# A change to a kernel

A Trainium2 kernel in raw Bass. Each change is traced through the code before it is run; then its result is given, and at the end why.

## The inputs

From the reference program:

~~~python
kernel_name = 'mk_prb_d1_jaxref_r8_c63ea5'
~~~

The reference program's inputs, by name, type and shape:

~~~text
L0_attn_x: float32 [4, 1024, 128]
L0_attn_W_attn: float32 [128, 384]
L0_attn_b_attn: float32 [384]
L0_attn_W_proj: float32 [128, 128]
L0_attn_b_proj: float32 [128]
L0_attn_score_gain: float32 []
L0_ffn_gate_w: float32 [128, 8]
L0_ffn_gate_b: float32 [8]
L0_ffn_w1: float32 [8, 128, 256]
L0_ffn_b1: float32 [8, 256]
L0_ffn_w2: float32 [8, 128, 256]
L0_ffn_b2: float32 [8, 256]
L0_ffn_wg: float32 [8, 256, 256]
L0_ffn_bg: float32 [8, 256]
L0_ffn_w3: float32 [8, 256, 128]
L0_ffn_b3: float32 [8, 128]
~~~

## The kernel

This version passes the check below. Parts that the changes do not touch are left out, as marked.

~~~python
from contextlib import ExitStack
import concourse.bass as bass
from concourse import mybir
F32 = mybir.dt.float32
BF16 = mybir.dt.bfloat16
I32 = mybir.dt.int32
ALU = mybir.AluOpType
ACT = mybir.ActivationFunctionType
AX = mybir.AxisListType.X
P = 128
LN_EPS = 1e-5
SMALL = 1e-6
HUGE = 1e30
TINY = 1e-37
HALF = 512
TERMS = ((0, 3, 0), (3, 5, 1), (5, 6, 2))
NK = 6
VW = 10
SUM_R, SUM_U = 8, 9
def wait(engine, semaphore, value):
    if isinstance(value, int) and value <= 0:
        return
    engine.wait_ge(semaphore, value)
def layer_kernel(nc, x, w_attn, b_attn, w_proj, b_proj, score_gain, gate_w, gate_b,
                 w1, b1, w2, b2, wg, bg, w3, b3, out):
    B, T, C = x.shape
    E, _, F = w1.shape
    H = 16
    D = C // H
    N = B * T
    NT = N // P
    TB = T // P
    assert C == P and D == 8 and F == 2 * P
    TOPK = 2
    NX = -(-(N * TOPK + E * (P - 1)) // P)
    NX += -NX % 4
    XW = C + 2
    NQ = B * H // 4
    CH = T // HALF
    STEPS = [(c, j) for c in range(CH) for j in range(TB) if P * j < HALF * (c + 1)]
    NS = len(STEPS)
    NH = 2 * NS
    LOW = [max(0, P * j - HALF * c) for c, j in STEPS]
    DIAG = [P * j >= HALF * c for c, j in STEPS]
    ND = 2 * sum(DIAG)
    masks_to = lambda y: y // NH * ND + sum(DIAG[z // 2] for z in range(y % NH + 1))
    PIECES, MCOLS = [], TB - 1
# ... lines 48 to 63 left out
    NP = len(PIECES)
    ENDS = [max(k for k in range(NS) if STEPS[k][0] == c) for c in range(CH)]
    LAST = [2 * max(k for k in range(NS) if STEPS[k][0] == c) + 1 for c in range(CH)]
    PLAN = ["V", "VA", "V", "VA", "V", "VA", "VA", "VA", "", "V", "", "", "V", "", "", "",
            "V", "VA", "V", "VA", "V", "VA", "VA", "VA"]
    PIECE_OF = [(h, e) for h in range(NH) for e in PLAN[h]]
    assert len(PIECE_OF) == NP
    R_POOL = {1, 3, 5, 7, 8, 10, 12, 14, 17, 19, 21, 23}
    RLAG, AVLAG = 2, 5
    NU, NW = 8, 8
    NSLOT, NPB = 5, 2
    QUAD_SLOTS = -(-4 * NS // NSLOT) * NSLOT
    slot_of = lambda n: n % (4 * NS) % NSLOT
    def slot_free(n):
        q, k = divmod(n, 4 * NS)
        v = q * QUAD_SLOTS + k - NSLOT
        return v // QUAD_SLOTS * 4 * NS + min(v % QUAD_SLOTS + 1, 4 * NS)
    def pieces_done(m, engine):
        q, k = divmod(m, NP)
        return q * sum(e == engine for _, e in PIECE_OF) + sum(e == engine for _, e in PIECE_OF[:k + 1])
    NE = B - 1
    MID = NQ // 2 - 1
    def by_pool(i, y):
        if isinstance(i, int) and (i == 0 and y < POOL_FROM or i > 0 and y < 0):
            return False
        return y % NH in R_POOL
    POOL_FROM = 2 * NH - 16
    DRAIN = ((0, 1), (2, 3), (4, 5))
    ROUTE_M, ROUTE_PLACES, ROUTE_STEPS = 13, 30, 33
    ctx = ExitStack()
    with ctx:
        def sb(name, shape, dt=F32):
            return ctx.enter_context(nc.sbuf_tensor(name, shape, dt))
        def sem(name):
            return ctx.enter_context(nc.semaphore(name))
        def dram(name, shape, dt=F32):
            return nc.dram_tensor(name, shape, dt, kind="Internal").ap()
        qk_d = dram("qk_stacked", [2, B * P, NK, T], BF16)
# ... lines 102 to 106 left out
        ys_d = dram("weighted_y", [N * TOPK + 4 * P, C])
        ident = sb("ident", [P, P])
        tri = sb("earlier", [P, P])
        ones = sb("ones", [P, P])
        causal = sb("causal", [P, P])
        usel = sb("usel", [P, VW])
        iota8 = sb("iota8", [P, E])
        iota_t = sb("iota_t", [P, NT])
        iota_x = sb("iota_x", [P, NX + 4])
        wa = sb("wa", [P, 3 * C])
        wgate = sb("wgate", [P, E])
        wp = sb("wp", [P, C])
        bq = sb("bq", [P, 1])
        bq_s = sb("bq_s", [P, 1])
        bv = sb("bv", [P, C])
        sel = sb("sel", [P, TB, C])
        bgate = sb("bgate", [P, E])
        bp = sb("bp", [P, C])
        gain = sb("gain", [P, 1])
        gsign = sb("gsign", [P, 4])
# ... lines 127 to 131 left out
        logit = sb("logit", [P, NT, E])
# ... lines 133 to 138 left out
        w12, wgs, w3s, b12, bgs, b3s = [weights.enter_context(nc.sbuf_tensor(name, shape, F32)) for name, shape in (
# ... lines 140 to 143 left out
        x_t = weights.enter_context(nc.sbuf_tensor("x_t", [P, NT, C], F32))
        qkf = x_t[:, :, :].rearrange("p n c -> p (n c)").rearrange("p (a s t) -> p a s t", a=2, s=2)
        early = weights.enter_context(ExitStack())
        xnb = [early.enter_context(nc.sbuf_tensor(f"xnb{i}", [P, TB, C], F32)) for i in range(2)]
        xnT = [early.enter_context(nc.sbuf_tensor(f"xnT{i}", [P, T], F32)) for i in range(2)]
        vb = [early.enter_context(nc.sbuf_tensor(f"vb{i}", [P, 4, TB, 4, VW], F32)) for i in range(2)]
        xnT_all = early.enter_context(nc.sbuf_tensor("xnT_all", [P, B, T], F32))
        early.close()
        parts = [weights.enter_context(nc.sbuf_tensor(f"parts{b}", [P, 2, 3, T], BF16)) for b in (0, 2)]
        weights.enter_context(nc.sbuf_tensor("rest_of_vb", [P, 2 * (TB * C + T + 4 * TB * 4 * VW) - 6 * T], F32))
        parts.append(weights.enter_context(nc.sbuf_tensor("parts3", [P, 2, 3, T], BF16)))
# ... lines 155 to 160 left out
        bank = [ctx.enter_context(nc.psum_tensor(f"bank{i}", [P, 2, HALF], F32)) for i in range(4)]
        c_pool, c_vec = sem("constants_pool"), sem("constants_vec")
        w_in, w_ffn = sem("small_weights_in"), sem("ffn_weights_in")
        x_in, w_late = [sem("x_in0"), sem("x_in1")], sem("late_weights_in")
        xn_ready = [sem("xn_ready_vec"), sem("xn_ready_pool")]
        s_gain = sem("gain_sign")
        ln_v, ln_s = sem("ln_vector"), sem("ln_sqrt")
        xnb_ready, tr_done, xnT_ready = sem("xnb_ready"), sem("xn_transposed"), sem("xnT_ready")
        xnT_kept = sem("xnT_kept")
        q_mm, k_mm, v_mm, g_mm = sem("q_mm"), sem("k_mm"), sem("v_mm"), sem("gate_mm")
        qk_f = sem("qk_float_ready")
        v_ev, lg_ev, k_mean, m_mm = sem("v_evacuated"), sem("logits_evacuated"), sem("k_mean"), sem("k_mean_mm")
        part_a, part_b = sem("part_rounded"), sem("second_part_rounded_vec")
        part_v, part_p = [[sem(f"{n}_{e}") for e in ("pool", "vec")] for n in ("part_rest", "last_part_rounded")]
        part_out = [sem(f"parts_stored{b}") for b in range(B)]
        v_out = [sem("v_stored0"), sem("v_stored1")]
        route, r_mm, r_exp = sem("route"), sem("route_mm"), sem("route_exp")
        z_out, row_end, xs_out = sem("xs_emptied"), sem("row_ends"), sem("xs_scattered")
        qk_in = [sem("quad_in0"), sem("quad_in1")]
# ... lines 180 to 195 left out
        B_POOL = 2
# ... lines 197 to 200 left out
        def tmp(name, shape, dt=F32):
            return phase.enter_context(nc.sbuf_tensor(name, shape, dt))
# ... lines 203 to 215 left out
        phase.enter_context(nc.sbuf_tensor("before_rest", [P, NU * 2 * HALF], F32))
# ... lines 217 to 220 left out
        U = [tmp(f"U{i}", [P, 2, HALF]) for i in range(NU)]
        W = [tmp(f"W{i}", [P, 2, HALF]) for i in range(NW)]
# ... lines 223 to 226 left out
        QS = [tmp(f"QS{i}", [P, 2, T], BF16) for i in range(2)]
        KS = [tmp(f"KS{i}", [P, 4, T], BF16) for i in range(2)]
        VS = [tmp(f"VS{i}", [P, TB, 4, VW]) for i in range(2)]
# ... lines 230 to 239 left out
        sg = [tmp(f"sg{i}", [P, F]) for i in range(2)]
        sT = [tmp(f"sT{i}", [P, 2, P]) for i in range(2)]
        mrow, sums, fw = tmp("mrow", [P, NE, H, TB]), tmp("sums", [P, 2, NE, P]), tmp("fw", [P, 3, NE * P])
        phase.close()
        x_v = x.rearrange("b (t p) c -> p (b t) c", p=P)
        out_v = out.rearrange("b (t p) c -> p (b t) c", p=P)
        flat = [bk[:, :, :].rearrange("p a n -> p (a n)") for bk in bank]
        row = lambda v: v.rearrange("(a n) -> a n", a=1)
        s_q = s_d.rearrange("k (q g) t -> q k g t", g=4)
        v_bias = bv[:, :].unsqueeze(1).to_broadcast([P, TB, C])
        qk_q = qk_d.rearrange("s (q hh r d) k t -> s q r (d k) hh t", hh=2, r=2, d=D)
        def rows_of(ap, n):
            return ap.to_broadcast([P, n])
        score = lambda n: bank[slot_of(n) // 2][:, slot_of(n) % 2, :]
        piece = lambda m: bank[2 + m % NPB][:, 1, :]
        def piece_sums(engine, bs, to, quads):
            for e in "VA":
                engine.wait_ge(p_used[e], pieces_done(NP * quads - 1, e))
            by_n = msum[:, :, :, :].rearrange("p (b q) g n -> p n b (q g)", b=B)
            for n in range(TB):
                if n == TB - 1:
                    engine.memset(to[:, :, :, n], 0.0).then_inc(m_row, 1)
                elif TB - 1 + n < MCOLS:
                    engine.tensor_tensor(to[:, :, :, n], by_n[:, n, bs, :], by_n[:, TB - 1 + n, bs, :], ALU.add).then_inc(m_row, 1)
                else:
                    engine.tensor_copy(to[:, :, :, n], by_n[:, n, bs, :]).then_inc(m_row, 1)
        rounds = [x for b in range(B + 1) for x in ((b, 0), (b - 1, 1)) if 0 <= x[0] < B and x[0] < B - 2 * x[1]]
        rounded = lambda b, n, s: 2 * rounds.index((b, n)) + 2 - s
        def take_off(engine, b, s, n):
            e, par = divmod(b, 2)
            if n == 0:
                engine.wait_ge(part_a, rounded(b, 0, s))
                if e:
                    engine.wait_ge(part_p[0], 2 * par + 2 - s)
                engine.tensor_tensor(rest[par][:, s, :], qkf[:, par, s, :], parts[b][:, s, 0, :], ALU.subtract).then_inc(part_v[e], 1)
            else:
                engine.wait_ge(part_b if e else part_a, 2 * par + 2 - s if e else rounded(b, 1, s))
                engine.wait_ge(part_v[e], 2 * par + 2 - s)
                engine.tensor_tensor(parts[b][:, s, 2, :], rest[par][:, s, :], parts[b][:, s, 1, :],
                                     ALU.subtract).then_inc(part_p[e], 1)
        def experts(engine, t):
            at = 4 * (t - 1) if not isinstance(t, int) or t else 0
            return nc.values_load_multi_w_load_instructions(
                te[0:1, at:at + 8] if isinstance(at, int) else te[0:1, bass.ds(at, 8)], engines=[engine],
                min_val=0, max_val=E - 1, skip_runtime_bounds_check_because="te is a minimum with E - 1")[1]
        block = ctx.enter_context(nc.Block())
        @block.sync
        def _(sp):
# ... lines 288 to 292 left out
            for k in range(4):
                sp.dma_start(empty_rows[:, :, k, :], xt4[:, k:k + 1, :].to_broadcast([P, NX // 4, XW])).then_inc(z_out, 16)
            with sp.Fori(0, B // 2) as i:
                for par in range(2):
                    sp.wait_ge(v_ev, i * 2 + par + 3)
                    for hq in range(4):
                        sp.dma_start(v_d[i * 8 + par * 4 + hq].rearrange("p t n -> p (t n)"),
                                     vb[par][:, hq].rearrange("p t g n -> p (t g n)")).then_inc(v_out[par], 16)
            def load_quad(q, par):
                for r in range(2):
                    rows = slice(64 * r, 64 * r + NK * D)
                    sp.dma_start(QS[par][rows, :, :], qk_q[0, q, r]).then_inc(qk_in[par], 16)
                    sp.dma_start(KS[par][rows, r::2, :], qk_q[1, q, r]).then_inc(qk_in[par], 16)
                sp.dma_start(VS[par][:, :, :, :].rearrange("p t g n -> p t (g n)"), v_d[q]).then_inc(qk_in[par], 16)
            def store_quad(q, i, par):
                sp.wait_ge(acc_ev, (q + 1) * CH)
                for k, at in enumerate((SUM_R, SUM_U)):
                    sp.dma_start(s_q[q, k], yq[par][at::32, :, :].rearrange("g c n -> g (c n)")).then_inc(s_out[par], 16)
                for g in range(4):
                    sp.dma_start(y_d[q * 4 + g], yq[par][32 * g:32 * g + D, :, :].rearrange("p c n -> p (c n)"),
                                 ).then_inc(y_out[par], 16)
            for b in range(B):
                of_b = parts[b]
                for n in range(3):
                    for s in (1, 0):
                        if n < 2:
                            wait(sp, *((part_a, rounded(b, n, s)) if n == 0 or b < B // 2 else (part_b, 2 * (b % 2) + 2 - s)))
                        else:
                            sp.wait_ge(part_p[b // 2], 2 * (b % 2) + 2 - s)
# ... lines 322 to 332 left out
            def next_quad(i, par):
                store_quad(i * 2 + par, i, par)
                sp.wait_ge(u_used, i * (2 * NH) + (par + 1) * NH)
                load_quad(i * 2 + (par + 2), par)
# ... lines 337 to 345 left out
            for to, v, n in ((b12[:, :, 0:F], b1, F), (b12[:, :, F:2 * F], b2, F), (bgs[:, :, :], bg, F), (b3s[:, :, :], b3, C)):
                sp.dma_start(to, v.rearrange("(a e) n -> a e n", a=1).to_broadcast([P, E, n])).then_inc(w_ffn, 16)
            with sp.Fori(1, MID - 1) as i:
                for par in range(2):
# ... lines 350 to 354 left out
            def ffn_sp(i, k):
                wait(sp, f["tx"], i - 3)
                sp.dma_start(xt[k][:, :], xs_t[i]).then_inc(fx[k], 16)
            for i in range(8):
                ffn_sp(i, i % 4)
            def load_y(b):
                sp.dma_start(yT[b][:, :], y_d[b * H:(b + 1) * H].rearrange("h d t -> (h d) t")).then_inc(y_in[b], 16)
            def ffn_tiles_sp(lo, hi):
                with sp.Fori(lo, hi) as t:
                    for k in range(4):
                        ffn_sp(t * 4 + k, k)
# ... lines 366 to 413 left out
            def store(lo, hi):
                sp.dma_start(out_v[:, lo:hi, :], xr[:, lo:hi, :]).then_inc(res_out, 16)
# ... lines 416 to 425 left out
        def _(pool):
            pool.memset(ident[:, :], 0.0).then_inc(c_pool, 1)
            pool.memset(tri[:, :], 0.0).then_inc(c_pool, 1)
            pool.memset(ones[:, :], 1.0).then_inc(c_pool, 1)
            pool.memset(sel[:, :, :], 0.0).then_inc(c_pool, 1)
            pool.memset(xt4[:, :, :], 0.0).then_inc(c_pool, 1)
# ... lines 432 to 451 left out
            with pool.Fori(0, B // 2) as i:
                at = bass.ds(i * 2 * TB + TB, TB)
                of_row = lambda k: lnw[:, k, at].unsqueeze(2).to_broadcast([P, TB, C])
                pool.tensor_tensor(xn[:, at, :], x_t[:, at, :], of_row(4), ALU.subtract).then_inc(xn_ready[1], 1)
                pool.wait_ge(xn_ready[1], i * 2 + 1)
                pool.tensor_tensor(xn[:, at, :], xn[:, at, :], of_row(3), ALU.mult).then_inc(xn_ready[1], 1)
            for par in range(2):
                pool.memset(QS[par][:, :, :], 0.0).then_inc(c_pool, 1)
# ... lines 460 to 464 left out
            pool.wait_ge(z_out, 16 * 4)
            pool.wait_ge(route, ROUTE_STEPS)
            for k in range(TOPK):
                wait(pool, xs_out, 16 * k * NT)
# ... lines 469 to 499 left out
            def x_and_bias(b):
                pool.wait_ge(x_again, 16)
                pool.wait_ge(w_late, 48)
                some = xr[:, b * TB:(b + 1) * TB, :]
                pool.tensor_tensor(some, some, bp[:, :].unsqueeze(1).to_broadcast([P, TB, C]), ALU.add).then_inc(res_x, 1)
            def times_scale(b):
                pool.wait_ge(y_in[b], 16)
                pool.wait_ge(sc_in[b], 16)
                pool.tensor_tensor(yT[b][:, :], yT[b][:, :], scale[b][:, :], ALU.mult).then_inc(yn_ready, 1)
# ... lines 509 to 523 left out
            pool.wait_ge(res_y, NE)
            for b in range(B_POOL):
                tiles = slice(b * TB, (b + 1) * TB)
                pool.wait_ge(gathered[b], 16 * TOPK)
                for k in range(TOPK):
                    wait(pool, res_p, b * TOPK + k)
                    pool.tensor_tensor(xr[:, tiles, :], xr[:, tiles, :], gat[:, k, tiles, :], ALU.add).then_inc(res_p, 1)
        @block.scalar
        def _(act):
            act.dma_start(wa[:, :], w_attn).then_inc(w_in, 16)
            act.dma_start(gain[:, :], rows_of(score_gain, 1)).then_inc(w_in, 16)
            act.dma_start(bq[:, :], b_attn[0:C].rearrange("(p a) -> p a", a=1)).then_inc(w_in, 16)
            act.dma_start(bv[:, :], rows_of(row(b_attn[2 * C:3 * C]), C)).then_inc(w_in, 16)
            act.dma_start(wgate[:, :], gate_w).then_inc(w_in, 16)
            act.dma_start(bgate[:, :], rows_of(row(gate_b), E)).then_inc(w_late, 16)
            act.dma_start(wp[:, :], w_proj).then_inc(w_late, 16)
            act.dma_start(bp[:, :], rows_of(row(b_proj), C)).then_inc(w_late, 16)
            act.wait_ge(ln_v, 3 * B + 1)
            act.activation(lnw[:, 1, :], lnw[:, 0, :], ACT.Sqrt).then_inc(ln_s, 1)
            act.wait_ge(w_in, 16 * 5)
            act.activation(gsign[:, 0:1], gain[:, :], ACT.Sign).then_inc(s_gain, 1)
            act.activation(gsign[:, 1:2], gain[:, :], ACT.Abs).then_inc(s_gain, 1)
            act.wait_ge(s_gain, 1)
            act.activation(bq_s[:, :], bq[:, :], ACT.Copy, scale=gsign[:, 0:1]).then_inc(s_gain, 1)
            act.wait_ge(s_gain, 3)
            with act.Fori(0, B // 2) as i:
                for par in range(2):
                    act.wait_ge(xn_ready[par], i * (1 + par) + (1 + par))
                    act.copy(xnb[par][:, :, :], xn[:, bass.ds(i * 2 * TB + par * TB, TB), :]).then_inc(xnb_ready, 1)
                for par in range(2):
                    act.wait_ge(tr_done, i * 2 + par + 1)
                    act.activation(xnT[par][:, :], flat[par], ACT.Identity,
                                   accum_out=ksum[:, bass.ds(i * 2 + par, 1)]).then_inc(xnT_ready, 1)
                for par in range(2):
                    act.wait_ge(g_mm, i * 2 + par + 1)
                    act.copy(logit[:, bass.ds(i * 2 * TB + par * TB, TB), :].rearrange("p t e -> p (t e)"),
                             bank[par][:, 0, 0:TB * E]).then_inc(lg_ev, 1)
                for par in range(2):
                    act.wait_ge(xnT_ready, i * 2 + par + 1)
                    act.copy(xnT_all[:, bass.ds(i * 2 + par, 1), :].rearrange("p a t -> p (a t)"),
                             xnT[par][:, :]).then_inc(xnT_kept, 1)
            for b, n in rounds:
                par = b % 2
                if (b, n) == (B - 1, 0):
                    act.wait_ge(route, ROUTE_PLACES)
                    act.activation(rs[:, 5, :], rs[:, 4, :], ACT.Exp).then_inc(r_exp, 1)
                if n == 0:
                    act.wait_ge(m_mm, b + 1)
                    act.activation(k_off[:, par:par + 1], bank[2][:, 0, 0:1], ACT.Copy, scale=-1.0 / T).then_inc(k_mean, 1)
                    act.wait_ge(k_mm, b + 1)
                    act.wait_ge(k_mean, b + 1)
                    act.activation(qkf[:, par, 1, :], flat[0], ACT.Identity, bias=k_off[:, par:par + 1]).then_inc(qk_f, 1)
                    act.wait_ge(q_mm, b + 1)
                    act.activation(qkf[:, par, 0, :], flat[1], ACT.Identity,
                                   scale=gsign[:, 0:1], bias=bq_s[:, 0:1]).then_inc(qk_f, 1)
                    for stored in v_out:
                        act.wait_ge(stored, 64 * min(b, B // 2) + 1)
                for s in (1, 0):
                    if n == 0:
                        act.wait_ge(qk_f, 2 * b + 4 - s)
                    else:
                        act.wait_ge(part_v[b // 2], 2 * par + 2 - s)
                    act.copy(parts[b][:, s, n, :], rest[par][:, s, :] if n else qkf[:, par, s, :]).then_inc(part_a, 1)
            act.wait_ge(route, ROUTE_STEPS)
            def attention_act(i, first, drain, xs=range(2 * NH)):
                for x in xs:
# ... lines 590 to 616 left out
                    if z % NH in LAST and not ((z < 0 and first) or (z >= 0 and drain)):
# ... lines 618 to 621 left out
                        if not (isinstance(q, int) and q < 2):
                            act.wait_ge(y_out[z // NH % 2], 64 * (i + z // NH // 2) + z // NH % 2)
                            act.wait_ge(s_out[z // NH % 2], 32 * (i + z // NH // 2) + z // NH % 2)
                        act.copy(yq[z // NH % 2][:, STEPS[z % NH // 2][0], :], bank[3][:, 0, :]).then_inc(acc_ev, 1)
            def msum_at(q, g, col):
                return msum[:, q, g, col:col + 1] if isinstance(q, int) else msum[:, bass.ds(q, 1), g, col]
# ... lines 628 to 630 left out
            def ffn_act(i, par, lo, hi):
                o = 1 - par
                if lo >= 0 and hi > 0:
                    act.wait_ge(f["tx"], i + 1)
                    wait(act, f["mx"], i - 1)
                    act.copy(xT[par][:, :], bank[0][:, 0, 0:P]).then_inc(f["cx"], 1)
                if lo >= 2 and hi > -2:
                    act.wait_ge(f["tz"], i - 1)
                    wait(act, f["mg"], i - 3)
                    act.copy(zT[par][:, :, :].rearrange("p a n -> p (a n)"), bank[1][:, 0, 0:F]).then_inc(f["cz"], 1)
                if lo >= 3 and hi > -3:
                    act.wait_ge(f["bg"], i - 2)
                    wait(act, f["ts"], i - 4)
                    act.activation(sg[o][:, :], gb[o][:, :], ACT.Silu).then_inc(f["sl"], 1)
                if lo >= 4 and hi > -4:
                    act.wait_ge(f["ts"], i - 3)
                    wait(act, f["my"], i - 5)
                    act.copy(sT[par][:, :, :].rearrange("p a n -> p (a n)"), bank[2][:, 0, 0:F]).then_inc(f["cs"], 1)
            for i in range(8):
                if i < len(DRAIN):
# ... lines 651 to 658 left out
            attention_act(MID, True, False)
            attention_act(MID + 1, False, True)
        @block.tensor
        def _(pe):
            pe.wait_ge(c_pool, 13)
            pe.wait_ge(w_in, 16 * 5)
            with pe.Fori(0, B // 2) as i:
                for par in range(2):
                    pe.wait_ge(xnb_ready, i * 2 + par + 1)
                    for t in range(TB):
                        last = pe.transpose(flat[par][:, t * P:(t + 1) * P], xnb[par][:, t, :], ident[:, :])
                    last.then_inc(tr_done, 1)
                for par in range(2):
                    pe.wait_ge(xnT_ready, i * 2 + par + 1)
                    for t in range(TB):
                        last = pe.matmul(bank[par][:, 0, t * E:(t + 1) * E], xnT[par][:, t * P:(t + 1) * P], wgate[:, :],
                                         start=True, stop=True)
                    last.then_inc(g_mm, 1)
                for par in range(2):
                    pe.wait_ge(v_ev, i * 2 + par + 1)
                    for t in range(TB):
                        last = pe.matmul(flat[2 + par][:, t * P:(t + 1) * P], xnT[par][:, t * P:(t + 1) * P],
                                         wa[:, 2 * C:3 * C], start=True, stop=True)
                    last.then_inc(v_mm, 1)
            def k_and_q(b):
                pe.wait_ge(xnT_kept, b + 1)
                for s, done in ((1, k_mm), (0, q_mm)):
                    pe.wait_ge(qk_f, b * 2 + 2 - s)
                    if s == 1:
                        pe.matmul(bank[2][:, 0, 0:1], wa[:, C:2 * C], ksum[:, bass.ds(b, 1)],
                                  start=True, stop=True).then_inc(m_mm, 1)
                    for c in range(CH):
                        last = pe.matmul(bank[1 - s][:, c, :], wa[:, s * C:(s + 1) * C],
                                         xnT_all[:, bass.ds(b, 1), c * HALF:(c + 1) * HALF].rearrange("p a t -> p (a t)"),
                                         start=True, stop=True)
                    last.then_inc(done, 1)
            pe.wait_ge(v_ev, B + 2)
            pe.wait_ge(lg_ev, B)
            k_and_q(0)
            k_and_q(1)
            pe.wait_ge(route, ROUTE_M)
            m_all = rt[4][:, :, :].rearrange("p t e -> p (t e)")
            pe.matmul(bank[3][:, 0, 0:NT * E], tri[:, :], m_all, start=True, stop=True).then_inc(r_mm, 1)
            pe.matmul(bank[3][:, 1, 0:NT * E], ones[:, :], m_all, start=True, stop=True).then_inc(r_mm, 1)
            with pe.Fori(2, B) as b:
                k_and_q(b)
            def attention_pe(i, first, drain, xs=range(2 * NH)):
                for x in xs:
                    par, h = divmod(x, NH)
                    if not drain:
                        c, j = STEPS[h // 2]
                        lo, p = LOW[h // 2], h % 2
                        if h == 0:
                            pe.wait_ge(qk_in[par], (i + 1) * (16 * 5))
                        for r in range(2):
                            wait(pe, w_done, i * (4 * NH) + slot_free(2 * x + r))
                            pe.matmul(score(2 * x + r)[:, 0:HALF - lo], KS[par][:, 2 * p + r, P * j:P * (j + 1)],
                                      QS[par][:, p, HALF * c + lo:HALF * (c + 1)], start=True, stop=True).then_inc(s_ready, 1)
                    for m, (at_h, e) in enumerate(PIECE_OF):
                        if not drain and at_h == h:
                            before = PIECE_OF[m - NPB][1]
                            wait(pe, p_used[before], i * pieces_done(2 * NP - 1, before)
                                 + pieces_done(par * NP + m - NPB, before))
                            at = 0
                            for g, n, k, w, _ in PIECES[m]:
                                last = pe.matmul(piece(m)[:, at:at + w], QS[par][:, g // 2, P * n:P * (n + 1)],
                                                 KS[par][:, g, k:k + w], start=True, stop=True)
                                at += w
                            last.then_inc(p_ready, 1)
                    y, z = x - AVLAG, x - AVLAG - 1
                    has_r = not ((y < 0 and first) or (y >= 0 and drain))
                    has_u = not ((z < 0 and first) or (z >= 0 and drain))
                    if has_r:
                        pe.wait_ge(r_ready[y % NW], i * (2 * NH // NW) + (y // NW + 1))
                    if has_u and z % NH not in LAST:
                        average(z, U[z % NU], True).then_inc(u_used, 1)
                    if has_r:
                        if STEPS[y % NH // 2][1] == 0 and y % 2 == 0:
                            wait(pe, acc_ev, i * (2 * CH) + (y // NH * CH + STEPS[y % NH // 2][0]))
                        average(y, W[y % NW], False).then_inc(r_used, 1)
                        if y % NH in LAST:
                            average(y, U[y % NU], True).then_inc(u_used, 1)
            def average(y, src, of_u):
                c, j = STEPS[y % NH // 2]
                lo = LOW[y % NH // 2]
                for r in range(2):
                    g = y % 2 * 2 + r
                    last = pe.matmul(bank[3][32 * g:32 * g + VW, 0, lo:HALF],
                                     usel[:, :] if of_u else VS[y // NH % 2][:, j, g, :], src[:, r, 0:HALF - lo],
                                     start=(j == 0 and not of_u), stop=(y % NH // 2 in ENDS and of_u),
                                     skip_group_check=True)
                return last
            pe.wait_ge(route, ROUTE_STEPS)
            pe.wait_ge(qk_f, 2 * B + 2)
            attention_pe(0, True, False)
# ... lines 754 to 806 left out
            def ffn_tiles_pe(lo, hi):
                with pe.Fori(lo, hi) as t:
                    es = experts(mybir.EngineType.PE, t)
                    for k in range(4):
                        ffn_pe(t * 4 + k, t, k, 9, 1, lambda back: es[k - back + 5])
# ... lines 812 to 849 left out
        def _(vec):
            vec.memset(usel[:, :], 0.0).then_inc(c_vec, 1)
            vec.memset(msum[:, :, :, :], 0.0).then_inc(c_vec, 1)
            for par in range(2):
                vec.memset(vb[par][:, :, :, :, :], 0.0).then_inc(c_vec, 1)
            vec.wait_ge(c_vec, 4)
            vec.memset(usel[:, SUM_U:SUM_U + 1], 1.0).then_inc(c_vec, 1)
            for par in range(2):
                vec.memset(vb[par][:, :, :, :, SUM_R], 1.0).then_inc(v_out[par], 1)
                vec.memset(gate_v[:, :], 0.0).then_inc(v_ev, 1)
                vec.wait_ge(v_ev, par + 1)
                vec.memset(rest[par][:, 0, 0:1], 0.0).then_inc(qk_f, 1)
            for n, stored in enumerate((y_out, s_out)):
                vec.memset(k_off[:, n:n + 1], 0.0).then_inc(stored[1], 1)
            with vec.Fori(0, B // 2) as i:
                for par in range(2):
# ... lines 866 to 875 left out
                    vec.wait_ge(ln_v, i * 6 + 3 * par + 2)
                    vec.tensor_copy(mv[:, bass.ds(first, TB), :], mvb[:, :, :]).then_inc(ln_v, 1)
            vec.wait_ge(ln_v, 3 * B)
            vec.tensor_scalar(lnw[:, 0, :], mv[:, :, 1], LN_EPS, None, ALU.add).then_inc(ln_v, 1)
            vec.wait_ge(ln_s, 1)
            vec.reciprocal(lnw[:, 2, :], lnw[:, 1, :]).then_inc(ln_v, 1)
            vec.wait_ge(ln_v, 3 * B + 2)
            vec.tensor_tensor(lnw[:, 3, :], lnw[:, 0, :], lnw[:, 2, :], ALU.mult).then_inc(ln_v, 1)
            vec.wait_ge(ln_v, 3 * B + 3)
            vec.tensor_tensor(lnw[:, 4, :], lnw[:, 3, :], lnw[:, 1, :], ALU.add).then_inc(ln_v, 1)
            vec.wait_ge(ln_v, 3 * B + 4)
            vec.reciprocal(lnw[:, 2, :], lnw[:, 4, :]).then_inc(ln_v, 1)
# ... lines 888 to 890 left out
            vec.tensor_copy(lnw[:, 4, :], mv[:, :, 0]).then_inc(ln_v, 1)
            vec.wait_ge(ln_v, 3 * B + 7)
            with vec.Fori(0, B // 2) as i:
                for t in range(TB):
                    at = bass.ds(i * 2 * TB + t, 1)
                    last = vec.tensor_scalar(xn[:, at, :].rearrange("p a c -> p (a c)"),
                                             x_t[:, at, :].rearrange("p a c -> p (a c)"),
                                             lnw[:, 4, at], lnw[:, 3, at], ALU.subtract, ALU.mult)
                last.then_inc(xn_ready[0], 1)
            vec.wait_ge(w_in, 16 * 5)
            with vec.Fori(0, B // 2) as i:
                for par in range(2):
                    vec.wait_ge(v_mm, i * 2 + par + 1)
                    vec.wait_ge(v_out[par], i * 64 + 1)
                    for hq in range(4):
                        heads = lambda ap: ap[:, :, hq * 4 * D:(hq + 1) * 4 * D].rearrange("p t (g d) -> p t g d", d=D)
                        last = vec.tensor_tensor(vb[par][:, hq, :, :, 0:D], heads(flat[2 + par].rearrange("p (t c) -> p t c", c=C)),
                                                 heads(v_bias), ALU.add)
                    last.then_inc(v_ev, 1)
            steps = [0]
            def chain(*instructions):
                steps[0] += 1
                instructions[-1].then_inc(route, 1)
                vec.wait_ge(route, steps[0])
            by_e = lambda v: v.unsqueeze(2).to_broadcast([P, NT, E])
            e_of = iota8[:, :].unsqueeze(1).to_broadcast([P, NT, E])
            vec.wait_ge(c_pool, 13)
            vec.wait_ge(lg_ev, B)
            vec.wait_ge(w_late, 48)
            chain(vec.tensor_tensor(logit[:, :, :], logit[:, :, :], bgate[:, :].unsqueeze(1).to_broadcast([P, NT, E]), ALU.add))
            chain(vec.tensor_reduce(rs[:, 0, :], logit[:, :, :], AX, ALU.max))
            chain(vec.tensor_tensor(rt[0][:, :, :], logit[:, :, :], by_e(rs[:, 0, :]), ALU.is_equal))
            chain(vec.tensor_tensor(rt[1][:, :, :], rt[0][:, :, :], e_of, ALU.mult))
            chain(vec.tensor_reduce(rs[:, 1, :], rt[1][:, :, :], AX, ALU.min))
            chain(vec.tensor_tensor(rt[2][:, :, :], e_of, by_e(rs[:, 1, :]), ALU.is_equal))
            chain(vec.scalar_tensor_tensor(rt[0][:, :, :], rt[2][:, :, :], -HUGE, logit[:, :, :], ALU.mult, ALU.add))
            chain(vec.tensor_reduce(rs[:, 2, :], rt[0][:, :, :], AX, ALU.max))
            chain(vec.tensor_tensor(rt[1][:, :, :], rt[0][:, :, :], by_e(rs[:, 2, :]), ALU.is_equal))
            chain(vec.tensor_tensor(rt[3][:, :, :], rt[1][:, :, :], e_of, ALU.mult))
            chain(vec.tensor_reduce(rs[:, 3, :], rt[3][:, :, :], AX, ALU.min))
            chain(vec.tensor_tensor(rt[5][:, :, :], e_of, by_e(rs[:, 3, :]), ALU.is_equal),
                  vec.tensor_tensor(rs[:, 4, :], rs[:, 2, :], rs[:, 0, :], ALU.subtract))
            chain(vec.tensor_tensor(rt[4][:, :, :], rt[2][:, :, :], rt[5][:, :, :], ALU.add))
            assert steps[0] == ROUTE_M, steps
            vec.wait_ge(r_mm, 2)
            total = bank[3][:, 1, 0:NT * E].rearrange("p (t e) -> p t e", e=E)
            chain(vec.tensor_copy(rt[0][:, :, :], total))
            a, b_ = rt[0], rt[1]
            k = 1
            while k < NT:
                chain(vec.tensor_copy(b_[:, 0:k, :], a[:, 0:k, :]),
                      vec.tensor_tensor(b_[:, k:, :], a[:, k:, :], a[:, 0:NT - k, :], ALU.add))
                a, b_, k = b_, a, 2 * k
            upto, free = a, b_
            rank = bank[3][:, 0, 0:NT * E].rearrange("p (t e) -> p t e", e=E)
            chain(vec.tensor_tensor(rc[:, :, :], upto[:, NT - 1, :].unsqueeze(2).to_broadcast([P, E, NT]),
                                    iota_t[:, :].unsqueeze(1).to_broadcast([P, E, NT]), ALU.is_gt),
                  vec.tensor_tensor(rt[3][:, :, :], rank, upto[:, :, :], ALU.add))
            chain(vec.tensor_reduce(rce[:, 0, :], rc[:, :, :], AX, ALU.add),
                  vec.tensor_tensor(free[:, :, :], rt[3][:, :, :], total, ALU.subtract))
            a, k = 0, 1
            for b_ in (1, 2, 3):
                chain(vec.tensor_copy(rce[:, b_, 0:k], rce[:, a, 0:k]),
                      vec.tensor_tensor(rce[:, b_, k:], rce[:, a, k:], rce[:, a, 0:E - k], ALU.add))
# ... lines 955 to 968 left out
            def parts_of(b):
                for s in (1, 0):
                    take_off(vec, b, s, 0)
                for s in (1, 0):
                    vec.wait_ge(part_v[1], 2 * (b % 2) + 2 - s)
                    vec.tensor_copy(parts[b][:, s, 1, :], rest[b % 2][:, s, :]).then_inc(part_b, 1)
                for s in (1, 0):
                    take_off(vec, b, s, 1)
# ... lines 977 to 984 left out
            def attention_vec(i, masks=0):
                def mask(x):
                    if 0 <= x < masks and DIAG[x % NH // 2]:
                        vec.wait_ge(w_done, i * (4 * NH) + 2 * (x + 1))
                        vec.tensor_tensor(W[x % NW][:, :, 0:P], W[x % NW][:, :, 0:P],
                                          causal[:, :].unsqueeze(1).to_broadcast([P, 2, P]), ALU.mult).then_inc(w_mask, 1)
                for x in range(2 * NH):
                    par, h = divmod(x, NH)
# ... lines 993 to 1021 left out
            def ffn_vec(i, t, k, lo, hi, expert):
                par, o = k % 2, 1 - k % 2
                at_6 = bass.ds(i - 6, 1) if not isinstance(i, int) else slice(i - 6, i - 5)
                if lo >= 1 and hi > -1:
                    e = expert(1)
                    vec.wait_ge(f["mx"], i)
                    vec.tensor_tensor(xb[o][:, :], bank[0][:, 1, :], b12[:, bass.ds(e, 1), :].rearrange("p a n -> p (a n)"),
                                      ALU.add).then_inc(f["bx"], 1)
                    vec.wait_ge(f["bx"], i)
                    wait(vec, f["tz"], i - 2)
                    vec.tensor_tensor(zb[o][:, :], xb[o][:, 0:F], xb[o][:, F:2 * F], ALU.mult).then_inc(f["z"], 1)
                if lo >= 3 and hi > -3:
# ... lines 1034 to 1036 left out
                    vec.tensor_tensor(gb[o][:, :], bank[1][:, 1, 0:F], bgs[:, bass.ds(e, 1), :].rearrange("p a n -> p (a n)"),
                                      ALU.add).then_inc(f["bg"], 1)
                if lo >= 6:
                    vec.wait_ge(f["by"], i - 5)
# ... lines 1041 to 1043 left out
                if lo >= 5 and hi > -5:
# ... lines 1045 to 1047 left out
                    vec.tensor_tensor(yb[k - 1][:, :], bank[2][:, 1, 0:C], b3s[:, bass.ds(e, 1), :].rearrange("p a n -> p (a n)"),
                                      ALU.add).then_inc(f["by"], 1)
            es = experts(mybir.EngineType.DVE, 0)
            for i in range(8):
                ffn_vec(i, i // 4, i % 4, i, 1, lambda back: es[i - back + 1])
            def ffn_tiles_vec(lo, hi):
                with vec.Fori(lo, hi) as t:
                    es = experts(mybir.EngineType.DVE, t)
                    for k in range(4):
                        ffn_vec(t * 4 + k, t, k, 9, 1, lambda back: es[k - back + 5])
            def scales(at, ms, sums, fw):
                vec.tensor_tensor(fw[:, 1, :], sums[:, 1, :], ms, ALU.add).then_inc(fin_v, 1)
                vec.wait_ge(fin_v, at + 1)
                vec.tensor_scalar(fw[:, 2, :], fw[:, 1, :], 2.0 / T, SMALL, ALU.mult, ALU.add).then_inc(fin_v, 1)
                vec.wait_ge(fin_v, at + 2)
                vec.scalar_tensor_tensor(fw[:, 1, :], fw[:, 2, :], gsign[:, 3:4], fw[:, 2, :], ALU.mult, ALU.mult).then_inc(fin_v, 1)
                vec.wait_ge(fin_v, at + 3)
                vec.tensor_tensor(fw[:, 2, :], fw[:, 1, :], fw[:, 1, :], ALU.mult).then_inc(fin_v, 1)
                vec.wait_ge(fin_v, at + 4)
                vec.scalar_tensor_tensor(fw[:, 1, :], fw[:, 2, :], SMALL, sums[:, 0, :], ALU.mult, ALU.add).then_inc(fin_v, 1)
                vec.wait_ge(fin_v, at + 5)
                vec.tensor_scalar(fw[:, 2, :], fw[:, 1, :], TINY, None, ALU.max).then_inc(fin_v, 1)
                vec.wait_ge(fin_v, at + 6)
                vec.reciprocal(fw[:, 0, :], fw[:, 2, :]).then_inc(fin_v, 1)
            es = experts(mybir.EngineType.DVE, 2)
# ... lines 1073 to 1082 left out
            for b in range(NE):
# ... lines 1084 to 1088 left out
                some = xr[:, b * TB:(b + 1) * TB, :]
                vec.tensor_tensor(some, flat[3].rearrange("p (t c) -> p t c", c=C), some, ALU.add).then_inc(res_y, 1)
            es = experts(mybir.EngineType.DVE, NX // 4)
            for i in range(NX, NX + 6):
# ... lines 1093 to 1095 left out
            for k in range(TOPK):
                for b in range(B_POOL, B):
# ... lines 1098 to 1100 left out
                    tiles = slice(b * TB, (b + 1) * TB)
                    vec.tensor_tensor(xr[:, tiles, :], xr[:, tiles, :], gat[:, k, tiles, :], ALU.add).then_inc(res_v, 1)
            vec.wait_ge(sums_in, 16 * (2 + 2 + 4))
            vec.wait_ge(ms_t, 2)
# ... lines 1105 to 1107 left out
            for c in range(CH):
                vec.wait_ge(rb_mm, c + 1)
                half = slice(c * HALF, (c + 1) * HALF)
                vec.tensor_tensor(yT_l[:, half], yT_l[:, half], flat[1][:, half], ALU.mult).then_inc(yn_ready, 1)
            for c in range(CH):
                vec.wait_ge(proj, NE + c + 1)
                some = xr[:, NE * TB + c * TB // CH:NE * TB + (c + 1) * TB // CH, :]
                vec.tensor_tensor(some, bank[2][:, c, :].rearrange("p (t c) -> p t c", c=C), some, ALU.add).then_inc(res_y, 1)
_INS = ["L0_attn_x", "L0_attn_W_attn", "L0_attn_b_attn", "L0_attn_W_proj", "L0_attn_b_proj", "L0_attn_score_gain",
        "L0_ffn_gate_w", "L0_ffn_gate_b", "L0_ffn_w1", "L0_ffn_b1", "L0_ffn_w2", "L0_ffn_b2", "L0_ffn_wg",
        "L0_ffn_bg", "L0_ffn_w3", "L0_ffn_b3"]
def kernel(**inputs):
# ... lines 1120 to 1124 left out
    for name in _INS:
# ... lines 1126 to 1129 left out
        args.append(nc.dram_tensor("in_" + name, a.shape, mybir.dt.from_np(a.dtype), kind="ExternalInput").ap())
    shape = np.asarray(inputs["L0_attn_x"]).shape
    args.append(nc.dram_tensor("out", shape, F32, kind="ExternalOutput").ap())
# ... lines 1133 to 1136 left out
~~~

## The check

Each version is built for the chip and then run in the instruction-level simulator with its race detector on. The run must end, and the outputs must be finite and agree with the reference within bounds. A version can fail by a data race, a semaphore race, a deadlock, NaN or inf, wrong values, a read of memory that it has not written, or a refusal by the build. The simulator fills memory that was never written with NaN and refuses most reads of bytes that still belong to an earlier tile. The race detector takes semaphore waits and drains, with what follows from them, as order. Queue order serves between TensorE's matmuls and transposes, except in the row-tile case below; on another engine it does not order a compute instruction's write after an earlier compute instruction's read, whatever the distance. It also counts as data races, when nothing orders them, two engines on one PSUM bank and 32-partition quadrant, reads included; two matmuls from different row tiles of one tiling mode into one bank and quadrant; and two Pool instructions in which different Q7 cores both read or both write the same 16 partitions, the cores being counted from each operand's start partition. A wait on an engine's compute instruction covers its earlier compute instructions. Most reads of SBUF or PSUM bytes last written under another tensor's name are refused, padding included.

## Change 1, to the kernel above

~~~diff
--- before.py
+++ after.py
@@ -89,7 +89,7 @@
         return y % NH in R_POOL
     POOL_FROM = 2 * NH - 16
     DRAIN = ((0, 1), (2, 3), (4, 5))
-    ROUTE_M, ROUTE_PLACES, ROUTE_STEPS = 13, 30, 33
+    ROUTE_M, ROUTE_PLACES, ROUTE_STEPS = 12, 29, 32
     ctx = ExitStack()
     with ctx:
         def sb(name, shape, dt=F32):
@@ -113,8 +113,7 @@
         iota8 = sb("iota8", [P, E])
         iota_t = sb("iota_t", [P, NT])
         iota_x = sb("iota_x", [P, NX + 4])
-        wa = sb("wa", [P, 3 * C])
-        wgate = sb("wgate", [P, E])
+        wa = sb("wa", [P, 3 * C + E])
         wp = sb("wp", [P, C])
         bq = sb("bq", [P, 1])
         bq_s = sb("bq_s", [P, 1])
@@ -167,7 +166,7 @@
         ln_v, ln_s = sem("ln_vector"), sem("ln_sqrt")
         xnb_ready, tr_done, xnT_ready = sem("xnb_ready"), sem("xn_transposed"), sem("xnT_ready")
         xnT_kept = sem("xnT_kept")
-        q_mm, k_mm, v_mm, g_mm = sem("q_mm"), sem("k_mm"), sem("v_mm"), sem("gate_mm")
+        q_mm, k_mm, v_mm = sem("q_mm"), sem("k_mm"), sem("v_mm")
         qk_f = sem("qk_float_ready")
         v_ev, lg_ev, k_mean, m_mm = sem("v_evacuated"), sem("logits_evacuated"), sem("k_mean"), sem("k_mean_mm")
         part_a, part_b = sem("part_rounded"), sem("second_part_rounded_vec")
@@ -246,6 +245,11 @@
         flat = [bk[:, :, :].rearrange("p a n -> p (a n)") for bk in bank]
         row = lambda v: v.rearrange("(a n) -> a n", a=1)
         s_q = s_d.rearrange("k (q g) t -> q k g t", g=4)
+        VG = C + E
+        in_bank = HALF // VG
+        v_banks = lambda par: [(t, min(in_bank, TB - t), (bank[par][:, 0, :], bank[par][:, 1, :], bank[2][:, par, :])[t // in_bank])
+                               for t in range(0, TB, in_bank)]
+        v_tiles = lambda at, n: at[:, 0:n * VG].rearrange("p (t c) -> p t c", c=VG)
         v_bias = bv[:, :].unsqueeze(1).to_broadcast([P, TB, C])
         qk_q = qk_d.rearrange("s (q hh r d) k t -> s q r (d k) hh t", hh=2, r=2, d=D)
         def rows_of(ap, n):
@@ -530,11 +534,11 @@
                     pool.tensor_tensor(xr[:, tiles, :], xr[:, tiles, :], gat[:, k, tiles, :], ALU.add).then_inc(res_p, 1)
         @block.scalar
         def _(act):
-            act.dma_start(wa[:, :], w_attn).then_inc(w_in, 16)
+            act.dma_start(wa[:, 0:3 * C], w_attn).then_inc(w_in, 16)
             act.dma_start(gain[:, :], rows_of(score_gain, 1)).then_inc(w_in, 16)
             act.dma_start(bq[:, :], b_attn[0:C].rearrange("(p a) -> p a", a=1)).then_inc(w_in, 16)
             act.dma_start(bv[:, :], rows_of(row(b_attn[2 * C:3 * C]), C)).then_inc(w_in, 16)
-            act.dma_start(wgate[:, :], gate_w).then_inc(w_in, 16)
+            act.dma_start(wa[:, 3 * C:], gate_w).then_inc(w_in, 16)
             act.dma_start(bgate[:, :], rows_of(row(gate_b), E)).then_inc(w_late, 16)
             act.dma_start(wp[:, :], w_proj).then_inc(w_late, 16)
             act.dma_start(bp[:, :], rows_of(row(b_proj), C)).then_inc(w_late, 16)
@@ -555,10 +559,6 @@
                     act.activation(xnT[par][:, :], flat[par], ACT.Identity,
                                    accum_out=ksum[:, bass.ds(i * 2 + par, 1)]).then_inc(xnT_ready, 1)
                 for par in range(2):
-                    act.wait_ge(g_mm, i * 2 + par + 1)
-                    act.copy(logit[:, bass.ds(i * 2 * TB + par * TB, TB), :].rearrange("p t e -> p (t e)"),
-                             bank[par][:, 0, 0:TB * E]).then_inc(lg_ev, 1)
-                for par in range(2):
                     act.wait_ge(xnT_ready, i * 2 + par + 1)
                     act.copy(xnT_all[:, bass.ds(i * 2 + par, 1), :].rearrange("p a t -> p (a t)"),
                              xnT[par][:, :]).then_inc(xnT_kept, 1)
@@ -574,7 +574,7 @@
                     act.wait_ge(k_mean, b + 1)
                     act.activation(qkf[:, par, 1, :], flat[0], ACT.Identity, bias=k_off[:, par:par + 1]).then_inc(qk_f, 1)
                     act.wait_ge(q_mm, b + 1)
-                    act.activation(qkf[:, par, 0, :], flat[1], ACT.Identity,
+                    act.activation(qkf[:, par, 0, :], flat[3], ACT.Identity,
                                    scale=gsign[:, 0:1], bias=bq_s[:, 0:1]).then_inc(qk_f, 1)
                     for stored in v_out:
                         act.wait_ge(stored, 64 * min(b, B // 2) + 1)
@@ -665,20 +665,16 @@
             with pe.Fori(0, B // 2) as i:
                 for par in range(2):
                     pe.wait_ge(xnb_ready, i * 2 + par + 1)
+                    pe.wait_ge(v_ev, i * 2 + par + 1)
                     for t in range(TB):
                         last = pe.transpose(flat[par][:, t * P:(t + 1) * P], xnb[par][:, t, :], ident[:, :])
                     last.then_inc(tr_done, 1)
                 for par in range(2):
                     pe.wait_ge(xnT_ready, i * 2 + par + 1)
-                    for t in range(TB):
-                        last = pe.matmul(bank[par][:, 0, t * E:(t + 1) * E], xnT[par][:, t * P:(t + 1) * P], wgate[:, :],
-                                         start=True, stop=True)
-                    last.then_inc(g_mm, 1)
-                for par in range(2):
-                    pe.wait_ge(v_ev, i * 2 + par + 1)
-                    for t in range(TB):
-                        last = pe.matmul(flat[2 + par][:, t * P:(t + 1) * P], xnT[par][:, t * P:(t + 1) * P],
-                                         wa[:, 2 * C:3 * C], start=True, stop=True)
+                    for t, n, at in v_banks(par):
+                        for k in range(n):
+                            last = pe.matmul(at[:, k * VG:(k + 1) * VG], xnT[par][:, (t + k) * P:(t + k + 1) * P],
+                                             wa[:, 2 * C:3 * C + E], start=True, stop=True)
                     last.then_inc(v_mm, 1)
             def k_and_q(b):
                 pe.wait_ge(xnT_kept, b + 1)
@@ -688,18 +684,18 @@
                         pe.matmul(bank[2][:, 0, 0:1], wa[:, C:2 * C], ksum[:, bass.ds(b, 1)],
                                   start=True, stop=True).then_inc(m_mm, 1)
                     for c in range(CH):
-                        last = pe.matmul(bank[1 - s][:, c, :], wa[:, s * C:(s + 1) * C],
+                        last = pe.matmul(bank[0 if s else 3][:, c, :], wa[:, s * C:(s + 1) * C],
                                          xnT_all[:, bass.ds(b, 1), c * HALF:(c + 1) * HALF].rearrange("p a t -> p (a t)"),
                                          start=True, stop=True)
                     last.then_inc(done, 1)
             pe.wait_ge(v_ev, B + 2)
-            pe.wait_ge(lg_ev, B)
+            pe.wait_ge(lg_ev, B * len(v_banks(0)))
             k_and_q(0)
             k_and_q(1)
             pe.wait_ge(route, ROUTE_M)
             m_all = rt[4][:, :, :].rearrange("p t e -> p (t e)")
-            pe.matmul(bank[3][:, 0, 0:NT * E], tri[:, :], m_all, start=True, stop=True).then_inc(r_mm, 1)
-            pe.matmul(bank[3][:, 1, 0:NT * E], ones[:, :], m_all, start=True, stop=True).then_inc(r_mm, 1)
+            pe.matmul(bank[1][:, 0, 0:NT * E], tri[:, :], m_all, start=True, stop=True).then_inc(r_mm, 1)
+            pe.matmul(bank[1][:, 1, 0:NT * E], ones[:, :], m_all, start=True, stop=True).then_inc(r_mm, 1)
             with pe.Fori(2, B) as b:
                 k_and_q(b)
             def attention_pe(i, first, drain, xs=range(2 * NH)):
@@ -897,15 +893,19 @@
                                              x_t[:, at, :].rearrange("p a c -> p (a c)"),
                                              lnw[:, 4, at], lnw[:, 3, at], ALU.subtract, ALU.mult)
                 last.then_inc(xn_ready[0], 1)
+            vec.wait_ge(w_late, 48)
             vec.wait_ge(w_in, 16 * 5)
             with vec.Fori(0, B // 2) as i:
                 for par in range(2):
                     vec.wait_ge(v_mm, i * 2 + par + 1)
                     vec.wait_ge(v_out[par], i * 64 + 1)
-                    for hq in range(4):
-                        heads = lambda ap: ap[:, :, hq * 4 * D:(hq + 1) * 4 * D].rearrange("p t (g d) -> p t g d", d=D)
-                        last = vec.tensor_tensor(vb[par][:, hq, :, :, 0:D], heads(flat[2 + par].rearrange("p (t c) -> p t c", c=C)),
-                                                 heads(v_bias), ALU.add)
+                    heads = lambda ap, hq: ap[:, :, hq * 4 * D:(hq + 1) * 4 * D].rearrange("p t (g d) -> p t g d", d=D)
+                    for t, n, at in v_banks(par):
+                        vec.tensor_tensor(logit[:, bass.ds(i * 2 * TB + (par * TB + t), n), :], v_tiles(at, n)[:, :, C:VG],
+                                          bgate[:, :].unsqueeze(1).to_broadcast([P, n, E]), ALU.add).then_inc(lg_ev, 1)
+                        for hq in range(4):
+                            last = vec.tensor_tensor(vb[par][:, hq, t:t + n, :, 0:D], heads(v_tiles(at, n), hq),
+                                                     heads(v_bias[:, 0:n, :], hq), ALU.add)
                     last.then_inc(v_ev, 1)
             steps = [0]
             def chain(*instructions):
@@ -915,9 +915,7 @@
             by_e = lambda v: v.unsqueeze(2).to_broadcast([P, NT, E])
             e_of = iota8[:, :].unsqueeze(1).to_broadcast([P, NT, E])
             vec.wait_ge(c_pool, 13)
-            vec.wait_ge(lg_ev, B)
-            vec.wait_ge(w_late, 48)
-            chain(vec.tensor_tensor(logit[:, :, :], logit[:, :, :], bgate[:, :].unsqueeze(1).to_broadcast([P, NT, E]), ALU.add))
+            vec.wait_ge(lg_ev, B * len(v_banks(0)))
             chain(vec.tensor_reduce(rs[:, 0, :], logit[:, :, :], AX, ALU.max))
             chain(vec.tensor_tensor(rt[0][:, :, :], logit[:, :, :], by_e(rs[:, 0, :]), ALU.is_equal))
             chain(vec.tensor_tensor(rt[1][:, :, :], rt[0][:, :, :], e_of, ALU.mult))
@@ -933,7 +931,7 @@
             chain(vec.tensor_tensor(rt[4][:, :, :], rt[2][:, :, :], rt[5][:, :, :], ALU.add))
             assert steps[0] == ROUTE_M, steps
             vec.wait_ge(r_mm, 2)
-            total = bank[3][:, 1, 0:NT * E].rearrange("p (t e) -> p t e", e=E)
+            total = bank[1][:, 1, 0:NT * E].rearrange("p (t e) -> p t e", e=E)
             chain(vec.tensor_copy(rt[0][:, :, :], total))
             a, b_ = rt[0], rt[1]
             k = 1
@@ -942,7 +940,7 @@
                       vec.tensor_tensor(b_[:, k:, :], a[:, k:, :], a[:, 0:NT - k, :], ALU.add))
                 a, b_, k = b_, a, 2 * k
             upto, free = a, b_
-            rank = bank[3][:, 0, 0:NT * E].rearrange("p (t e) -> p t e", e=E)
+            rank = bank[1][:, 0, 0:NT * E].rearrange("p (t e) -> p t e", e=E)
             chain(vec.tensor_tensor(rc[:, :, :], upto[:, NT - 1, :].unsqueeze(2).to_broadcast([P, E, NT]),
                                     iota_t[:, :].unsqueeze(1).to_broadcast([P, E, NT]), ALU.is_gt),
                   vec.tensor_tensor(rt[3][:, :, :], rank, upto[:, :, :], ALU.add))
~~~

### Trace

1. The hunks in order.
- `ROUTE_M, ROUTE_PLACES, ROUTE_STEPS` each drop by one.
- `wgate` goes; `wa` grows to `3 * C + E` columns.
- Semaphore `g_mm` goes.
- New `VG`, `in_bank`, `v_banks`, `v_tiles`: PSUM `bank[par][:, 0]`, `bank[par][:, 1]`, `bank[2][:, par]`.
- ScalarE DMAs: `w_attn` to `wa[:, 0:3 * C]`, `gate_w` to `wa[:, 3 * C:]`, both on `w_in`.
- ScalarE logit copy goes, with its `g_mm` wait and `lg_ev` increment.
- ScalarE reads q from `flat[3]`.
- PE loop: `v_ev` wait moves before the transposes; one matmul of width VG yields v and logits.
- `k_and_q`: q goes to `bank[3]`; `lg_ev` target becomes `B * len(v_banks(0))`; routing matmuls go to `bank[1]`.
- VectorE: `w_late` wait moves up; logits plus `bgate` and v plus bias come from `v_banks`; first `chain` step goes; `total` and `rank` read `bank[1]`.

2. Shapes. `flat[par]` has 1024 columns and takes TB transposes and a T-wide read, so T = 1024, TB = 8, CH = 2. `rounds` and `parts` give B = 4; `iota8` and the three prefix steps give E = 8. VG = 136, `in_bank` = 3. `v_banks(par)` is (0, 3, `bank[par][:,0]`), (3, 3, `bank[par][:,1]`), (6, 2, `bank[2][:,par]`). The widest use is 408 of 512 columns, and each matmul writes 136 fp32 inside one bank with `start=True, stop=True`. Nothing accumulates, so cleared written-bits do no harm.

3. Counts. `lg_ev` rises 3 times for each of 4 batches: 12, equal to both new waits. The chain before the assert now has max, equal, mult, min, equal, stt, max, equal, mult, min, equal/subtract, add: 12 = `ROUTE_M`. Later steps all shift by one, which fits 29 and 32. `w_in` still gets five DMAs, 80. Lines 955 to 968 and 977 to 984 are left out.

4. Operands. `wa[:, 256:392]` joins v weights and gate weights; the two DMAs write disjoint columns, and PE waits `w_in` 80. Each new VectorE instruction has one PSUM input. `logit[:, ds(...), :]` is [P, n, 8], as are `v_tiles(at, n)[:, :, C:VG]` and the `bgate` broadcast. `heads(v_tiles, hq)` takes columns up to 128, shape [P, n, 4, 8], matching `vb[par][:, hq, t:t + n, :, 0:D]`. Tiles 0-2, 3-5, 6-7 cover all eight. `bgate` is covered by the earlier `vec.wait_ge(w_late, 48)`; those DMAs are issued at the head of ScalarE's queue, so no cycle forms.

5. PSUM in the PE loop. `v_ev` starts at 2 from the memsets; batch b's evacuation makes it b + 3. Trip 0: transposes wait `v_ev` 1 and 2. The matmuls into `bank[par]` wait `xnT_ready` par + 1, raised by the ScalarE activation that reads `flat[par]`. Trip 1: transposes into `bank[0]` wait `v_ev` 3 (batch 0 evacuated), into `bank[1]` wait 4. The matmuls into `bank[2][:, par]` follow those waits in PE's queue. Does VectorE reading `bank[2][:, 0]` collide with PE writing `bank[2][:, 1]`? Each half is 512 fp32, which the Trainium skill, PSUM — Partial Sum Buffer, gives as one whole bank, so they differ. ScalarE's read of `flat[par]` in trip 1 waits `tr_done`, behind the same `v_ev` wait.

6. Waits lost with the ScalarE copy: `act.wait_ge(g_mm, i * 2 + par + 1)`. Before the change this told ScalarE that PE's gate matmuls of that batch were done. Those followed the transposes that read `xnb` and came after earlier v matmuls.
- `xnb[par]` rewritten in trip 1: ScalarE waited `tr_done` 1 and 2 in trip 0, which covers the transposes' reads.
- `xnT[par]` rewritten in trip 1 by the activation, after `tr_done` 3 + par. Its PE readers are the trip 0 matmuls, earlier on PE than the transpose that raises `tr_done`; a wait on an engine's compute instruction covers its earlier compute instructions.
- Its ScalarE reader is the trip 0 copy to `xnT_all`, raising `xnT_kept`. That is a write after a read on one engine, where queue order does not serve. In trip 1 ScalarE first copies `xnb[par]` (`xnb_ready` 3 + par), PE waits that value, transposes, raises `tr_done`, and ScalarE waits it. The `xnb` copy is later on ScalarE than the `xnT_all` copies, so the wait covers them.

7. `lg_ev` increments now come from VectorE. PE and VectorE both wait for the final value 12, which only the last increment meets. `logit` is then read by the reduce after that wait.

8. First `k_and_q` calls. `pe.wait_ge(v_ev, B + 2)` = 6 covers every VectorE read of banks 0, 1, 2 before k goes to `bank[0]` and the mean to `bank[2][:, 0, 0:1]`. ScalarE's last `flat[0]` read is covered through `xnT_ready` 4. `bank[3]` has no earlier user in the printed lines. `qk_f` starts at 2; batch b's k read gives 2b + 3, its q read 2b + 4. For b = 1, k waits 3 and q waits 4, so `bank[3]` is rewritten only after ScalarE read batch 0's q. For b = 3, q waits 8, batch 2's q read.

9. Routing in `bank[1]`. PE writes it after `v_ev` 6 and `route` 12; its last ScalarE read was in the loop. VectorE reads `total` and `rank` after `r_mm` 2. With q in `bank[3]`, `k_and_q(2)` and `(3)` touch only banks 0, 2, 3 while VectorE reads `bank[1]`. The next PE writer of `bank[1]` is `score` slots 2 and 3, after `pe.wait_ge(route, ROUTE_STEPS)` = 32.

10. `bank[3]` in attention. `piece(m)` writes `bank[3][:, 1]` and `average` writes `bank[3][:, 0]`. Has ScalarE finished reading batch 3's q? `pe.wait_ge(qk_f, 2 * B + 2)` = 10 = 2·3 + 4, exactly that read.

11. `qkf` aliases `x_t`, and `parts[0]`, `parts[2]` and `parts[3]` overlay the early tensors. ScalarE's first `qkf` write waits `k_mm` 1, behind PE's `v_ev` 6, which follows `xn_ready` waits through `xnb_ready`. `parts[0]` is written after `qk_f` waits downstream of the same PE wait, which covers PE's reads of `xnT` and `xnb`, and after the unchanged `v_out` waits. SBUF use is equal: `wa` gains the 32 bytes `wgate` frees, so all later offsets shift together or not at all.

12. Deadlock in the loop? PE trip 1 needs `v_ev` 3, which needs `v_mm` 1 (PE trip 0) and `v_out[0]` 1 (memset). VectorE trip 1 needs `v_out[par]` 65 from SP's stores, which wait `v_ev` par + 3. VectorE's `xn` loop ends before the v loop. Every wait points to earlier work.

13. Weighing. No printed line leaves a shared bank or buffer unordered, and the counts agree. The riskiest new access is the trip 1 transpose into `bank[par]` after VectorE's reads of v and logits, closed by the moved `pe.wait_ge(v_ev, i * 2 + par + 1)`. Next is ScalarE's rewrite of `xnT`, closed through `xnb_ready` and `tr_done`. The version is expected to pass.

Verdict before the run: it passes the check (chance of passing: 82 in 100).

### Result

The version passed the check.

## Why change 1 passed

A near version read memory that it had not written, or went out of bounds:

~~~text
RuntimeError: Attempt to read data for psum tensor bank3 (id: 4) accessed memory that's partially uninitialized
~~~

From that version to this one:

~~~diff
--- before.py
+++ after.py
@@ -575,5 +575,5 @@
                     act.activation(qkf[:, par, 1, :], flat[0], ACT.Identity, bias=k_off[:, par:par + 1]).then_inc(qk_f, 1)
                     act.wait_ge(q_mm, b + 1)
-                    act.activation(qkf[:, par, 0, :], flat[1], ACT.Identity,
+                    act.activation(qkf[:, par, 0, :], flat[3], ACT.Identity,
                                    scale=gsign[:, 0:1], bias=bq_s[:, 0:1]).then_inc(qk_f, 1)
                     for stored in v_out:
@@ -685,5 +685,5 @@
                                   start=True, stop=True).then_inc(m_mm, 1)
                     for c in range(CH):
-                        last = pe.matmul(bank[1 - s][:, c, :], wa[:, s * C:(s + 1) * C],
+                        last = pe.matmul(bank[0 if s else 3][:, c, :], wa[:, s * C:(s + 1) * C],
                                          xnT_all[:, bass.ds(b, 1), c * HALF:(c + 1) * HALF].rearrange("p a t -> p (a t)"),
                                          start=True, stop=True)
@@ -695,6 +695,6 @@
             pe.wait_ge(route, ROUTE_M)
             m_all = rt[4][:, :, :].rearrange("p t e -> p (t e)")
-            pe.matmul(bank[3][:, 0, 0:NT * E], tri[:, :], m_all, start=True, stop=True).then_inc(r_mm, 1)
-            pe.matmul(bank[3][:, 1, 0:NT * E], ones[:, :], m_all, start=True, stop=True).then_inc(r_mm, 1)
+            pe.matmul(bank[1][:, 0, 0:NT * E], tri[:, :], m_all, start=True, stop=True).then_inc(r_mm, 1)
+            pe.matmul(bank[1][:, 1, 0:NT * E], ones[:, :], m_all, start=True, stop=True).then_inc(r_mm, 1)
             with pe.Fori(2, B) as b:
                 k_and_q(b)
@@ -932,5 +932,5 @@
             assert steps[0] == ROUTE_M, steps
             vec.wait_ge(r_mm, 2)
-            total = bank[3][:, 1, 0:NT * E].rearrange("p (t e) -> p t e", e=E)
+            total = bank[1][:, 1, 0:NT * E].rearrange("p (t e) -> p t e", e=E)
             chain(vec.tensor_copy(rt[0][:, :, :], total))
             a, b_ = rt[0], rt[1]
@@ -941,5 +941,5 @@
                 a, b_, k = b_, a, 2 * k
             upto, free = a, b_
-            rank = bank[3][:, 0, 0:NT * E].rearrange("p (t e) -> p t e", e=E)
+            rank = bank[1][:, 0, 0:NT * E].rearrange("p (t e) -> p t e", e=E)
             chain(vec.tensor_tensor(rc[:, :, :], upto[:, NT - 1, :].unsqueeze(2).to_broadcast([P, E, NT]),
                                     iota_t[:, :].unsqueeze(1).to_broadcast([P, E, NT]), ALU.is_gt),
~~~

The weak place is attention's read of the whole first half of `bank[3]`. The rule comes from the message: a read of PSUM bytes that were never written is refused.

In attention, `act.copy(yq[...], bank[3][:, 0, :])` reads 128 partitions by 512 columns. `average` writes only `bank[3][32 * g:32 * g + VW, 0, lo:HALF]`, 10 of each 32 partitions. Before the change, the v matmuls into `flat[2 + par]` filled all of `bank[3]` early on. The change moves them to `v_banks`, which never names `bank[3]`.

In the near version q still went to `bank[1 - s]`, so the only earlier writers of `bank[3]` were the routing matmuls into `0:NT * E`, which is 32 × 8 = 256 columns. Columns 256 to 511 stayed unwritten on 22 partitions of each quadrant. That fits "bank3 ... partially uninitialized"; the message does not name the reader, and this copy is the likely one.

The line that keeps this version right is `bank[0 if s else 3][:, c, :]`. For q it writes both halves on all 128 partitions, long before the copy. Routing moves to `bank[1]`, so that VectorE's reads stay apart from the later q writes.

`store_quad` stores only partitions 0 to 9 of each 32, so the unwritten bytes likely never reach an output on a chip (not run).

The trace in hindsight. Steps 5, 8, 9 and 10 closed the ordering of the reassigned banks and carried the forecast, but the place that broke the near version was missed. Step 8 noted that `bank[3]` "has no earlier user", and step 10 checked it only for races. Neither asked who fills the partitions that `average` skips before the copy to `yq`. Step 13 therefore ranked another access as riskiest.

No step noted that the early loop now writes only 272 of 512 columns of each `bank[2]` half; the pass shows that no reader reaches unwritten bytes there. Step 2 inferred T, B and E, and step 3's 29 and 32 rested on left-out lines; the pass is consistent with both.

To carry over. When a change moves matmuls out of a PSUM bank, list every later read of that bank that is wider than its own producer's write. Check that some earlier instruction still writes those partitions and columns.
